# A change to a kernel

A Trainium2 kernel in Tile. Each change is traced through the code before it is run; then its result is given, and at the end why.

## The inputs

The reference program's inputs, by name, type and shape:

~~~text
x: float32 [32, 64, 256]
cond_1024: float32 [32, 256]
L0_cond_Wx: float32 [256, 1024]
L0_cond_Wh: float32 [256, 1024]
L0_cond_b: float32 [1024]
L0_ffn_k0: bool [512, 1024]
L0_ffn_k1: bool [1024, 1024]
L0_ffn_k2: bool [1024, 256]
L0_ffn_s0: float32 []
L0_ffn_s1: float32 []
L0_ffn_s2: float32 []
~~~

## The kernel

This version passes the check below.

~~~python
from collections import deque
from contextlib import ExitStack
import concourse.bass as bass
import concourse.tile as tile
from concourse import mybir
from concourse.bass import ts
from concourse._compat import with_exitstack
F32 = mybir.dt.float32
F32R = mybir.dt.float32r
U8 = mybir.dt.uint8
AF = mybir.ActivationFunctionType
ALU = mybir.AluOpType
PSUM = bass.MemoryType.PSUM
@with_exitstack
def lstm_ffn(ctx: ExitStack, tc: tile.TileContext, x, cond, wx_d, wh_d, b_d, k0_d, k1_d, k2_d, s0_d, s1_d, s2_d, out):
    nc = tc.nc
    P = 128
    N, T, D = x.shape
    H = cond.shape[1]
    G = 4 * H
    NQ = 4
    HQ = H // NQ
    F0 = k0_d.shape[1]
    F1 = k1_d.shape[1]
    FC0, FC1 = F0 // P, F1 // P
    NM = G // P
    SB = 16
    NB = T // SB
    TB = SB * N
    SH = 4
    PER_STEP = 12
    const = ctx.enter_context(tc.tile_pool(name="const", bufs=1))
    xpool = ctx.enter_context(tc.tile_pool(name="x", bufs=4))
    gpool = ctx.enter_context(tc.tile_pool(name="xg", bufs=NB))
    apool = ctx.enter_context(tc.tile_pool(name="act", bufs=22))
    hpool = ctx.enter_context(tc.tile_pool(name="hist", bufs=2))
    cell = ctx.enter_context(tc.tile_pool(name="cell", bufs=2))
    opool = ctx.enter_context(tc.tile_pool(name="o", bufs=2))
    upool = ctx.enter_context(tc.tile_pool(name="bits", bufs=4))
    ps_g = ctx.enter_context(tc.tile_pool(name="ps_g", bufs=2, space=PSUM))
    ps_f = ctx.enter_context(tc.tile_pool(name="ps_f", bufs=4, space=PSUM))
    ps_o = ctx.enter_context(tc.tile_pool(name="ps_o", bufs=2, space=PSUM))
    ctx.enter_context(tc.manual_schedule())
    def act(shape, dtype, name):
        return apool.tile(shape, dtype, tag="act", name=name)
    xq = {}
    def load_x(i, half, engines):
        t = xq[i, half] = xpool.tile([P, SB // 2, HQ], F32, tag="x", name=f"x{i}_{half}")
        t0 = i * SB + half * (SB // 2)
        for q in range(NQ):
            engines[q % len(engines)].dma_start(
                out=t[q * N : (q + 1) * N], in_=x[:, t0 : t0 + SB // 2, ts(q, HQ)]
            )
    wx_rows = wx_d.rearrange("(q b j) g -> q j b g", q=NQ, b=2)
    wxf = []
    def load_wx(g, engine):
        t = act([P, 2, H], F32, f"wx{g}")
        for q in range(NQ):
            engine.dma_start(out=t[q * 32 : (q + 1) * 32], in_=wx_rows[q, :, :, ts(g, H)])
        wxf.append(t)
    load_wx(0, nc.gpsimd)
    load_x(0, 0, [nc.sync])
    load_x(0, 1, [nc.scalar, nc.sync])
    for g in range(1, 4):
        load_wx(g, nc.scalar)
    b_raw = const.tile([P, 32], F32, name="b_raw")
    nc.vector.memset(b_raw, 0.0)
    b_rows = b_d.rearrange("(g q b j) -> q g b j", g=4, q=NQ, b=2)
    for q in range(NQ):
        nc.gpsimd.dma_start(out=b_raw[q * 32 : q * 32 + NM], in_=b_rows[q])
    bias = const.tile([P, 32], F32, name="bias")
    load_x(1, 0, [nc.sync])
    load_x(1, 1, [nc.sync])
    h_first = const.tile([P, HQ], F32, name="h_first")
    for q in range(NQ):
        nc.gpsimd.dma_start(out=h_first[q * N : (q + 1) * N, :], in_=cond[:, ts(q, HQ)])
    wh = const.tile([P, 2, G], F32, name="wh")
    wh_rows = wh_d.rearrange("(q b j) g -> q j b g", q=NQ, b=2)
    for q in range(NQ):
        nc.sync.dma_start(out=wh[q * 32 : (q + 1) * 32], in_=wh_rows[q])
    scales = []
    for i, s_d in enumerate((s0_d, s1_d, s2_d)):
        s = const.tile([P, 1], F32, name=f"s{i}")
        nc.gpsimd.dma_start(out=s, in_=s_d.partition_broadcast(P))
        scales.append(s)
    sgn2, nsgn2, nsgn = [], [], []
    for i, s in enumerate(scales[:2]):
        g2 = const.tile([P, 1], F32, name=f"sgn2_{i}")
        nc.gpsimd.tensor_scalar(g2, s, 0.0, 4.0, ALU.is_ge, ALU.mult)
        nc.gpsimd.tensor_scalar(g2, g2, -2.0, 0.0, ALU.add, ALU.add)
        gn2 = const.tile([P, 1], F32, name=f"nsgn2_{i}")
        nc.gpsimd.tensor_scalar(gn2, g2, -1.0, 0.0, ALU.mult, ALU.add)
        gn = const.tile([P, 1], F32, name=f"nsgn_{i}")
        nc.gpsimd.tensor_scalar(gn, g2, -0.5, 0.0, ALU.mult, ALU.add)
        sgn2.append(g2)
        nsgn2.append(gn2)
        nsgn.append(gn)
    total = const.tile([P, 1], F32, name="total")
    nc.gpsimd.tensor_tensor(total, scales[0], sgn2[0], ALU.mult)
    nc.gpsimd.tensor_tensor(total, total, scales[1], ALU.mult)
    nc.gpsimd.tensor_tensor(total, total, sgn2[1], ALU.mult)
    nc.gpsimd.tensor_tensor(total, total, scales[2], ALU.mult)
    w0 = const.tile([P, 2, F0], F32R, name="w0")
    w1 = const.tile([P, FC0, F1], F32R, name="w1")
    w2 = const.tile([P, 2, FC1, P], F32R, name="w2")
    minus1 = const.tile([P, 1], F32, name="minus1")
    nc.gpsimd.memset(minus1, -1.0)
    k0_rows = k0_d.rearrange("(s q b j) g -> s b q j g", s=2, q=NQ, b=2)
    k1_rows = k1_d.rearrange("(k p) f -> k p f", p=P)
    k2_rows = k2_d.rearrange("(k p) f -> p k f", p=P)
    bits = {}
    def load_bits(i):
        if i >= 4 + FC0 + 2:
            return
        t = bits[i] = upool.tile([P, 1024], U8, tag="bits", name=f"bits{i}")
        if i < 4:
            for q in range(NQ):
                nc.sync.dma_start(out=t[q * 32 : (q + 1) * 32], in_=k0_rows[i % 2, i // 2, q])
        elif i < 4 + FC0:
            nc.sync.dma_start(out=t, in_=k1_rows[i - 4])
        else:
            nc.sync.dma_start(out=t.rearrange("p (k f) -> p k f", k=4), in_=k2_rows[:, ts(i - 4 - FC0, 4), :])
    def make_w0(k):
        for half in range(2):
            cols = ts(half, F0 // 2)
            tmp = act([P, F0 // 2], F32, f"w0t{k}{half}")
            nc.scalar.activation(tmp, bits[2 * k][:, cols], AF.Identity, scale=sgn2[0])
            nc.vector.scalar_tensor_tensor(
                w0[:, k, cols], bits[2 * k + 1][:, cols], nsgn2[0], tmp, ALU.mult, ALU.add
            )
            if half:
                load_bits(2 * k + 4)
                load_bits(2 * k + 5)
            yield
    def make_w1(k):
        nc.scalar.activation(w1[:, k, :], bits[4 + k], AF.Identity, bias=nsgn[1], scale=sgn2[1])
        load_bits(8 + k)
        yield
    def make_w2(k):
        for m in range(2):
            nc.scalar.activation(
                w2[:, m, ts(k, 4)].rearrange("p k (q j) -> p k q j", q=NQ),
                bits[4 + FC0 + k].rearrange("p (k q m j) -> p m k q j", k=4, q=NQ, m=2)[:, m],
                AF.Identity,
                bias=minus1,
                scale=2.0,
            )
            yield
    wxh, wxl = [], []
    def split_wx(g):
        hi = act([P, 2, 2, P], F32R, f"wxh{g}")
        lo = act([P, 2, 2, P], F32R, f"wxl{g}")
        for k in range(2):
            src = wxf[g][:, k, :].rearrange("p (q b j) -> p b q j", q=NQ, b=2)
            nc.scalar.copy(hi[:, k].rearrange("p b (q j) -> p b q j", q=NQ), src)
            nc.vector.tensor_tensor(
                lo[:, k].rearrange("p b (q j) -> p b q j", q=NQ),
                src,
                hi[:, k].rearrange("p b (q j) -> p b q j", q=NQ),
                ALU.subtract,
            )
        wxh.append(hi)
        wxl.append(lo)
    xT = {}
    def split_x(i):
        parts = [(act([P, TB], F32R, f"xh{i}_{k}"), act([P, TB], F32R, f"xl{i}_{k}")) for k in range(2)]
        xT[i] = parts
        for half in range(2):
            full = act([P, SB // 2, 2, N], F32, f"xT{i}_{half}")
            nc.vector.transpose(
                full.rearrange("p t b n -> p (t b n)"), xq[i, half].rearrange("p t j -> p (t j)")
            )
            for k in range(2):
                hi, lo = (p[:, ts(half, TB // 2)].rearrange("p (t n) -> p t n", n=N) for p in parts[k])
                nc.scalar.copy(hi, full[:, :, k, :])
                nc.vector.tensor_tensor(lo, full[:, :, k, :], hi, ALU.subtract)
            yield
    xg = {}
    def x_block(i):
        out_t = xg[i] = gpool.tile([P, SB, G // NQ], F32, tag="xg", name=f"xg{i}")
        for m in range(NM):
            g, b = divmod(m, 2)
            p = ps_f.tile([P, TB], F32, tag="pf", name=f"px{i}_{m}")
            n = 0
            for k in range(2):
                xh, xl = xT[i][k]
                for w, a in ((wxh, xh), (wxh, xl), (wxl, xh), (wxl, xl)):
                    nc.tensor.matmul(p, w[g][:, k, b, :], a, start=(n == 0), stop=(n == 7))
                    n += 1
                    if n < 8:
                        yield
            tmp = act([P, TB], F32, f"xb{i}_{m}")
            nc.scalar.activation(tmp, p, AF.Identity, bias=bias[:, m : m + 1])
            nc.vector.transpose(out_t[:, :, ts(m, 32)], tmp.rearrange("p (t n) -> p t n", n=N))
            yield
    wh_q = wh.rearrange("p k (g q j) -> p k q g j", g=4, q=NQ)
    hist, hparts = {}, {}
    def gates_from_h(t, hT):
        g = ps_g.tile([P, 4, HQ], F32, tag="gates", name=f"gates{t}")
        for k in range(2):
            for q in range(NQ):
                nc.tensor.matmul(
                    g[q * N : (q + 1) * N],
                    hT[:, k, :],
                    wh_q[:, k, q],
                    start=(k == 0),
                    stop=(k == 1),
                    skip_group_check=True,
                )
        return g
    def cell_step(t, g, c):
        a = cell.tile([P, 4, HQ], F32, tag="a", name=f"a{t}")
        nc.vector.tensor_tensor(
            a.rearrange("p g j -> p (g j)"), g.rearrange("p g j -> p (g j)"), xg[t // SB][:, t % SB, :], ALU.add
        )
        sig = cell.tile([P, 3, HQ], F32, tag="sig", name=f"sig{t}")
        nc.scalar.activation(sig, a[:, 0:3, :], AF.Sigmoid)
        cand = cell.tile([P, HQ], F32, tag="cand", name=f"cand{t}")
        nc.scalar.activation(cand, a[:, 3, :], AF.Tanh)
        kept = cell.tile([P, HQ], F32, tag="kept", name=f"kept{t}")
        nc.vector.tensor_mul(kept, sig[:, 1, :], c)
        new = cell.tile([P, HQ], F32, tag="new", name=f"new{t}")
        nc.vector.tensor_mul(new, sig[:, 0, :], cand)
        c = cell.tile([P, HQ], F32, tag="c", name=f"c{t}")
        nc.vector.tensor_add(c, kept, new)
        th = cell.tile([P, HQ], F32, tag="th", name=f"th{t}")
        nc.scalar.activation(th, c, AF.Tanh)
        h = cell.tile([P, HQ], F32, tag="h", name=f"h{t}")
        nc.vector.tensor_mul(h, sig[:, 2, :], th)
        i, s = divmod(t, SH)
        if s == 0:
            hist[i] = hpool.tile([P, 2, SH * N], F32, tag="hist", name=f"hist{i}")
        hT = hist[i][:, :, ts(s, N)]
        nc.vector.transpose(hT, h.rearrange("p (b j) -> p b j", b=2))
        return c, hT
    def split_h(i):
        b, s = divmod(i, SB // SH)
        if s == 0:
            hparts[b] = (
                hpool.tile([P, 2, TB], F32R, tag="hhi", name=f"hhi{b}"),
                hpool.tile([P, 2, TB], F32R, tag="hlo", name=f"hlo{b}"),
            )
        hi, lo = (p[:, :, ts(s, SH * N)] for p in hparts[b])
        full = hist.pop(i)
        nc.scalar.copy(hi, full)
        nc.vector.tensor_tensor(lo, full, hi, ALU.subtract)
    def evict(p, name):
        hi, lo = act([P, TB], F32R, f"{name}h"), act([P, TB], F32R, f"{name}l")
        nc.scalar.activation(hi, p, AF.Relu)
        nc.vector.scalar_tensor_tensor(lo, p, 0.0, hi, ALU.max, ALU.subtract)
        return hi, lo
    def ffn_block(b):
        hi, lo = hparts.pop(b)
        a0 = []
        for m in range(FC0):
            p = ps_f.tile([P, TB], F32, tag="pf", name=f"p0_{b}_{m}")
            for n, (k, a) in enumerate(((0, hi), (0, lo), (1, hi), (1, lo))):
                nc.tensor.matmul(p, w0[:, k, ts(m, P)], a[:, k, :], start=(n == 0), stop=(n == 3))
                if n < 3:
                    yield
            a0.append(evict(p, f"a0_{b}_{m}"))
            yield
        for half in range(2):
            load_x(b, half, [nc.sync])
        po = [ps_o.tile([P, TB], F32, tag="po", name=f"po{b}_{m}") for m in range(2)]
        a1 = {}
        def layer2(k):
            for m in range(2):
                for n in range(2):
                    nc.tensor.matmul(
                        po[m],
                        w2[:, m, k],
                        a1[k][n],
                        start=(k == 0 and n == 0),
                        stop=(k == FC1 - 1 and n == 1),
                    )
                    yield
            del a1[k]
        p1 = {}
        order = [(m, k) for ks in (range(0, 6), range(6, FC0)) for m in (0, 1) for k in ks]
        order += [(m, k) for m in range(2, FC1) for k in range(FC0)]
        for m, k in order:
            if k == 0:
                p1[m] = ps_f.tile([P, TB], F32, tag="pf", name=f"p1_{b}_{m}")
            for n in range(2):
                nc.tensor.matmul(
                    p1[m],
                    w1[:, k, ts(m, P)],
                    a0[k][n],
                    start=(k == 0 and n == 0),
                    stop=(k == FC0 - 1 and n == 1),
                )
                if not (k == FC0 - 1 and n == 1):
                    yield
            if k == FC0 - 1:
                a1[m] = evict(p1.pop(m), f"a1_{b}_{m}")
                yield
                if m >= 2:
                    yield from layer2(m - 2)
        yield from layer2(FC1 - 2)
        yield from layer2(FC1 - 1)
        for half in range(2):
            o = opool.tile([P, SB // 2, 2, 32], F32, tag="o", name=f"o{b}_{half}")
            for m in range(2):
                nc.vector.transpose(
                    o[:, :, m, :], po[m][:, ts(half, TB // 2)].rearrange("p (t n) -> p t n", n=N)
                )
            o = o.rearrange("p t m j -> p t (m j)")
            nc.vector.scalar_tensor_tensor(o, o, total, xq[b, half], ALU.mult, ALU.add)
            t0 = b * SB + half * (SB // 2)
            for q in range(NQ):
                nc.sync.dma_start(out=out[:, t0 : t0 + SB // 2, ts(q, HQ)], in_=o[q * N : (q + 1) * N])
    warm = const.tile([P, 2], F32, name="warm")
    nc.vector.memset(warm, 0.0)
    nc.scalar.activation(warm[:, 1:], warm[:, :1], AF.Sigmoid)
    split0 = split_x(0)
    next(split0)
    split_wx(0)
    next(split0)
    for _ in split0:
        pass
    nc.vector.transpose(bias, b_raw)
    hT = const.tile([P, 2, N], F32, name="hT_first")
    c = cell.tile([P, HQ], F32, tag="c", name="c_first")
    nc.vector.memset(c, 0.0)
    for n, _ in enumerate(x_block(0)):
        if n % 16 == 4 and n < 48:
            split_wx(n // 16 + 1)
        if n == 55:
            for _ in split_x(1):
                pass
    nc.vector.transpose(hT, h_first.rearrange("p (b j) -> p b j", b=2))
    def fill():
        for i in range(1, NB):
            yield from x_block(i)
        for b in range(NB):
            yield from ffn_block(b)
    def chores():
        load_x(2, 0, [nc.sync])
        load_x(2, 1, [nc.sync])
        for i in range(4):
            load_bits(i)
        yield
        yield
        yield
        yield
        yield from split_x(2)
        for k in range(2):
            yield from make_w0(k)
        load_x(3, 0, [nc.sync])
        load_x(3, 1, [nc.sync])
        for k in range(4):
            yield from make_w1(k)
        yield from split_x(3)
        for k in range(4, FC0):
            yield from make_w1(k)
        for k in range(2):
            yield from make_w2(k)
    work, chore = fill(), chores()
    for _ in range(8):
        next(work)
    for t in range(T):
        g = gates_from_h(t, hT)
        c, hT = cell_step(t, g, c)
        if t % SH == 0 and t:
            split_h(t // SH - 1)
        quota = 11 if t <= SB else PER_STEP
        for n in range(quota):
            if n in (3, 9):
                next(chore, None)
            next(work, None)
    split_h(T // SH - 1)
    for _ in work:
        pass
_INS = [
    "x", "cond_1024", "L0_cond_Wx", "L0_cond_Wh", "L0_cond_b",
    "L0_ffn_k0", "L0_ffn_k1", "L0_ffn_k2", "L0_ffn_s0", "L0_ffn_s1", "L0_ffn_s2",
]
def kernel(**inputs):
    import numpy as _np
    import concourse.bacc as _bacc
    import concourse.tile as _tile
    from concourse import mybir as _mybir
    from concourse.bass_utils import run_bass_kernel_spmd as _run
    nc = _bacc.Bacc("TRN2", target_bir_lowering=False, num_devices=1)
    arrays, args = {}, []
    for name in _INS:
        a = _np.ascontiguousarray(inputs[name])
        arrays[f"in_{name}_dram"] = a
        args.append(nc.dram_tensor(f"in_{name}_dram", a.shape, _mybir.dt.from_np(a.dtype), kind="ExternalInput").ap())
    x = inputs["x"]
    args.append(nc.dram_tensor("out_dram", x.shape, _mybir.dt.float32, kind="ExternalOutput").ap())
    with _tile.TileContext(nc) as tc:
        lstm_ffn(tc, *args)
    r = _run(nc, [arrays], core_ids=[0])
    return r.results[0]["out_dram"]
~~~

## The check

Each version is built for the chip and then run in the instruction-level simulator with its race detector on. The run must end, and the outputs must be finite and agree with the reference within bounds. A version can fail by a data race, a semaphore race, a deadlock, NaN or inf, wrong values, a read of memory that it has not written, or a refusal by the build. The simulator fills memory that was never written with NaN and refuses most reads of bytes that still belong to an earlier tile. Tile gives a tile its slot at its first write; tiles of one tag take their slots in the order in which the code first writes them, while other ready work may be reordered; a deadlock over slots is found when the kernel is built.

## Change 1, to the kernel above

~~~diff
--- before.py
+++ after.py
@@ -29,6 +29,7 @@
     TB = SB * N
     SH = 4
     PER_STEP = 12
+    LAG = SB + 1
     const = ctx.enter_context(tc.tile_pool(name="const", bufs=1))
     xpool = ctx.enter_context(tc.tile_pool(name="x", bufs=4))
     gpool = ctx.enter_context(tc.tile_pool(name="xg", bufs=NB))
@@ -53,24 +54,30 @@
             )
     wx_rows = wx_d.rearrange("(q b j) g -> q j b g", q=NQ, b=2)
     wxf = []
-    def load_wx(g, engine):
+    def load_wx(g, engines):
         t = act([P, 2, H], F32, f"wx{g}")
         for q in range(NQ):
-            engine.dma_start(out=t[q * 32 : (q + 1) * 32], in_=wx_rows[q, :, :, ts(g, H)])
+            engines[q % len(engines)].dma_start(out=t[q * 32 : (q + 1) * 32], in_=wx_rows[q, :, :, ts(g, H)])
         wxf.append(t)
-    load_wx(0, nc.gpsimd)
-    load_x(0, 0, [nc.sync])
-    load_x(0, 1, [nc.scalar, nc.sync])
-    for g in range(1, 4):
-        load_wx(g, nc.scalar)
     b_raw = const.tile([P, 32], F32, name="b_raw")
     nc.vector.memset(b_raw, 0.0)
+    warm = const.tile([P, 2], F32, name="warm")
+    nc.vector.memset(warm, 0.0)
+    load_wx(0, [nc.gpsimd])
+    load_x(0, 0, [nc.sync, nc.scalar])
+    load_x(0, 1, [nc.sync, nc.scalar])
+    nc.scalar.activation(warm[:, 1:], warm[:, :1], AF.Sigmoid)
     b_rows = b_d.rearrange("(g q b j) -> q g b j", g=4, q=NQ, b=2)
     for q in range(NQ):
         nc.gpsimd.dma_start(out=b_raw[q * 32 : q * 32 + NM], in_=b_rows[q])
     bias = const.tile([P, 32], F32, name="bias")
-    load_x(1, 0, [nc.sync])
-    load_x(1, 1, [nc.sync])
+    for g in range(1, 4):
+        load_wx(g, [nc.sync])
+    scales = []
+    for i, s_d in enumerate((s0_d, s1_d, s2_d)):
+        s = const.tile([P, 1], F32, name=f"s{i}")
+        nc.gpsimd.dma_start(out=s, in_=s_d.partition_broadcast(P))
+        scales.append(s)
     h_first = const.tile([P, HQ], F32, name="h_first")
     for q in range(NQ):
         nc.gpsimd.dma_start(out=h_first[q * N : (q + 1) * N, :], in_=cond[:, ts(q, HQ)])
@@ -78,11 +85,6 @@
     wh_rows = wh_d.rearrange("(q b j) g -> q j b g", q=NQ, b=2)
     for q in range(NQ):
         nc.sync.dma_start(out=wh[q * 32 : (q + 1) * 32], in_=wh_rows[q])
-    scales = []
-    for i, s_d in enumerate((s0_d, s1_d, s2_d)):
-        s = const.tile([P, 1], F32, name=f"s{i}")
-        nc.gpsimd.dma_start(out=s, in_=s_d.partition_broadcast(P))
-        scales.append(s)
     sgn2, nsgn2, nsgn = [], [], []
     for i, s in enumerate(scales[:2]):
         g2 = const.tile([P, 1], F32, name=f"sgn2_{i}")
@@ -120,18 +122,16 @@
             nc.sync.dma_start(out=t, in_=k1_rows[i - 4])
         else:
             nc.sync.dma_start(out=t.rearrange("p (k f) -> p k f", k=4), in_=k2_rows[:, ts(i - 4 - FC0, 4), :])
-    def make_w0(k):
-        for half in range(2):
-            cols = ts(half, F0 // 2)
-            tmp = act([P, F0 // 2], F32, f"w0t{k}{half}")
-            nc.scalar.activation(tmp, bits[2 * k][:, cols], AF.Identity, scale=sgn2[0])
-            nc.vector.scalar_tensor_tensor(
-                w0[:, k, cols], bits[2 * k + 1][:, cols], nsgn2[0], tmp, ALU.mult, ALU.add
-            )
-            if half:
-                load_bits(2 * k + 4)
-                load_bits(2 * k + 5)
-            yield
+    def make_w0(k, half):
+        cols = ts(half, F0 // 2)
+        tmp = act([P, F0 // 2], F32, f"w0t{k}{half}")
+        nc.scalar.activation(tmp, bits[2 * k][:, cols], AF.Identity, scale=sgn2[0])
+        nc.vector.scalar_tensor_tensor(
+            w0[:, k, cols], bits[2 * k + 1][:, cols], nsgn2[0], tmp, ALU.mult, ALU.add
+        )
+        if half:
+            load_bits(2 * k + 4)
+            load_bits(2 * k + 5)
     def make_w1(k):
         nc.scalar.activation(w1[:, k, :], bits[4 + k], AF.Identity, bias=nsgn[1], scale=sgn2[1])
         load_bits(8 + k)
@@ -146,53 +146,52 @@
                 scale=2.0,
             )
             yield
-    wxh, wxl = [], []
-    def split_wx(g):
-        hi = act([P, 2, 2, P], F32R, f"wxh{g}")
-        lo = act([P, 2, 2, P], F32R, f"wxl{g}")
+    xT = {}
+    def turn_x(i, half):
+        full = act([P, SB // 2, 2, N], F32, f"xT{i}_{half}")
+        nc.vector.transpose(
+            full.rearrange("p t b n -> p (t b n)"), xq[i, half].rearrange("p t j -> p (t j)")
+        )
+        xT[i, half] = full
+    wx = []
+    def order_wx(g):
+        t = act([P, 2, 2, P], F32, f"wxo{g}")
         for k in range(2):
-            src = wxf[g][:, k, :].rearrange("p (q b j) -> p b q j", q=NQ, b=2)
-            nc.scalar.copy(hi[:, k].rearrange("p b (q j) -> p b q j", q=NQ), src)
-            nc.vector.tensor_tensor(
-                lo[:, k].rearrange("p b (q j) -> p b q j", q=NQ),
-                src,
-                hi[:, k].rearrange("p b (q j) -> p b q j", q=NQ),
-                ALU.subtract,
-            )
-        wxh.append(hi)
-        wxl.append(lo)
-    xT = {}
-    def split_x(i):
-        parts = [(act([P, TB], F32R, f"xh{i}_{k}"), act([P, TB], F32R, f"xl{i}_{k}")) for k in range(2)]
-        xT[i] = parts
-        for half in range(2):
-            full = act([P, SB // 2, 2, N], F32, f"xT{i}_{half}")
-            nc.vector.transpose(
-                full.rearrange("p t b n -> p (t b n)"), xq[i, half].rearrange("p t j -> p (t j)")
-            )
-            for k in range(2):
-                hi, lo = (p[:, ts(half, TB // 2)].rearrange("p (t n) -> p t n", n=N) for p in parts[k])
-                nc.scalar.copy(hi, full[:, :, k, :])
-                nc.vector.tensor_tensor(lo, full[:, :, k, :], hi, ALU.subtract)
-            yield
+            nc.scalar.copy(
+                t[:, k].rearrange("p b (q j) -> p b q j", q=NQ),
+                wxf[g][:, k, :].rearrange("p (q b j) -> p b q j", q=NQ, b=2),
+            )
+        wx.append(t)
     xg = {}
     def x_block(i):
         out_t = xg[i] = gpool.tile([P, SB, G // NQ], F32, tag="xg", name=f"xg{i}")
         for m in range(NM):
             g, b = divmod(m, 2)
-            p = ps_f.tile([P, TB], F32, tag="pf", name=f"px{i}_{m}")
-            n = 0
-            for k in range(2):
-                xh, xl = xT[i][k]
-                for w, a in ((wxh, xh), (wxh, xl), (wxl, xh), (wxl, xl)):
-                    nc.tensor.matmul(p, w[g][:, k, b, :], a, start=(n == 0), stop=(n == 7))
-                    n += 1
-                    if n < 8:
-                        yield
+            p = ps_f.tile([P, 2, SB // 2, N], F32, tag="pf", name=f"px{i}_{m}")
+            for half in range(2):
+                for k in range(2):
+                    nc.tensor.matmul(
+                        p[:, half], wx[g][:, k, b, :], xT[i, half][:, :, k, :], start=(k == 0), stop=(k == 1), skip_group_check=True
+                    )
+                    if not (half and k):
+                        yield 2
             tmp = act([P, TB], F32, f"xb{i}_{m}")
-            nc.scalar.activation(tmp, p, AF.Identity, bias=bias[:, m : m + 1])
-            nc.vector.transpose(out_t[:, :, ts(m, 32)], tmp.rearrange("p (t n) -> p t n", n=N))
-            yield
+            nc.scalar.activation(
+                tmp, p.rearrange("p h t n -> p (h t n)"), AF.Identity, bias=bias[:, m : m + 1]
+            )
+            on_vector(
+                lambda out_t=out_t, m=m, tmp=tmp: nc.vector.transpose(
+                    out_t[:, :, ts(m, 32)], tmp.rearrange("p (t n) -> p t n", n=N)
+                )
+            )
+            yield 2
+    vector_queue = deque()
+    def on_vector(f):
+        vector_queue.append(f)
+    def flush_vector(n=None):
+        while vector_queue and n != 0:
+            vector_queue.popleft()()
+            n = None if n is None else n - 1
     wh_q = wh.rearrange("p k (g q j) -> p k q g j", g=4, q=NQ)
     hist, hparts = {}, {}
     def gates_from_h(t, hT):
@@ -213,6 +212,7 @@
         nc.vector.tensor_tensor(
             a.rearrange("p g j -> p (g j)"), g.rearrange("p g j -> p (g j)"), xg[t // SB][:, t % SB, :], ALU.add
         )
+        flush_vector()
         sig = cell.tile([P, 3, HQ], F32, tag="sig", name=f"sig{t}")
         nc.scalar.activation(sig, a[:, 0:3, :], AF.Sigmoid)
         cand = cell.tile([P, HQ], F32, tag="cand", name=f"cand{t}")
@@ -247,8 +247,23 @@
     def evict(p, name):
         hi, lo = act([P, TB], F32R, f"{name}h"), act([P, TB], F32R, f"{name}l")
         nc.scalar.activation(hi, p, AF.Relu)
-        nc.vector.scalar_tensor_tensor(lo, p, 0.0, hi, ALU.max, ALU.subtract)
+        on_vector(lambda: nc.vector.scalar_tensor_tensor(lo, p, 0.0, hi, ALU.max, ALU.subtract))
         return hi, lo
+    def output(b, po, parts, engines):
+        n = SB // parts
+        for part in range(parts):
+            o = opool.tile([P, n, 2, 32], F32, tag="o", name=f"o{b}_{part}")
+            for m in range(2):
+                nc.vector.transpose(o[:, :, m, :], po[m][:, ts(part, n * N)].rearrange("p (t n) -> p t n", n=N))
+                yield
+            o = o.rearrange("p t m j -> p t (m j)")
+            s0 = part * n % (SB // 2)
+            res = xq[b, part * 2 // parts][:, s0 : s0 + n]
+            nc.vector.scalar_tensor_tensor(o, o, total, res, ALU.mult, ALU.add)
+            t0 = b * SB + part * n
+            for q in range(NQ):
+                engines[q % len(engines)].dma_start(out=out[:, t0 : t0 + n, ts(q, HQ)], in_=o[q * N : (q + 1) * N])
+            yield
     def ffn_block(b):
         hi, lo = hparts.pop(b)
         a0 = []
@@ -257,25 +272,28 @@
             for n, (k, a) in enumerate(((0, hi), (0, lo), (1, hi), (1, lo))):
                 nc.tensor.matmul(p, w0[:, k, ts(m, P)], a[:, k, :], start=(n == 0), stop=(n == 3))
                 if n < 3:
-                    yield
+                    yield 1
             a0.append(evict(p, f"a0_{b}_{m}"))
-            yield
+            yield 1
+        flush_vector()
         for half in range(2):
             load_x(b, half, [nc.sync])
         po = [ps_o.tile([P, TB], F32, tag="po", name=f"po{b}_{m}") for m in range(2)]
         a1 = {}
-        def layer2(k):
+        def layer2(ks):
             for m in range(2):
-                for n in range(2):
-                    nc.tensor.matmul(
-                        po[m],
-                        w2[:, m, k],
-                        a1[k][n],
-                        start=(k == 0 and n == 0),
-                        stop=(k == FC1 - 1 and n == 1),
-                    )
-                    yield
-            del a1[k]
+                for k in ks:
+                    for n in range(2):
+                        nc.tensor.matmul(
+                            po[m],
+                            w2[:, m, k],
+                            a1[k][n],
+                            start=(k == 0 and n == 0),
+                            stop=(k == FC1 - 1 and n == 1),
+                        )
+                        yield 1
+            for k in ks:
+                del a1[k]
         p1 = {}
         order = [(m, k) for ks in (range(0, 6), range(6, FC0)) for m in (0, 1) for k in ks]
         order += [(m, k) for m in range(2, FC1) for k in range(FC0)]
@@ -291,44 +309,44 @@
                     stop=(k == FC0 - 1 and n == 1),
                 )
                 if not (k == FC0 - 1 and n == 1):
-                    yield
+                    yield 1
             if k == FC0 - 1:
+                flush_vector()
                 a1[m] = evict(p1.pop(m), f"a1_{b}_{m}")
-                yield
-                if m >= 2:
-                    yield from layer2(m - 2)
-        yield from layer2(FC1 - 2)
-        yield from layer2(FC1 - 1)
-        for half in range(2):
-            o = opool.tile([P, SB // 2, 2, 32], F32, tag="o", name=f"o{b}_{half}")
-            for m in range(2):
-                nc.vector.transpose(
-                    o[:, :, m, :], po[m][:, ts(half, TB // 2)].rearrange("p (t n) -> p t n", n=N)
-                )
-            o = o.rearrange("p t m j -> p t (m j)")
-            nc.vector.scalar_tensor_tensor(o, o, total, xq[b, half], ALU.mult, ALU.add)
-            t0 = b * SB + half * (SB // 2)
-            for q in range(NQ):
-                nc.sync.dma_start(out=out[:, t0 : t0 + SB // 2, ts(q, HQ)], in_=o[q * N : (q + 1) * N])
-    warm = const.tile([P, 2], F32, name="warm")
-    nc.vector.memset(warm, 0.0)
-    nc.scalar.activation(warm[:, 1:], warm[:, :1], AF.Sigmoid)
-    split0 = split_x(0)
-    next(split0)
-    split_wx(0)
-    next(split0)
-    for _ in split0:
-        pass
+                yield 1
+                if m >= 2 and m < FC1 - 1:
+                    yield from layer2([m - 2])
+        yield from layer2([FC1 - 3])
+        yield from layer2([FC1 - 2])
+        flush_vector()
+        yield from layer2([FC1 - 1])
+        if b < NB - 1:
+            outputs.append(output(b, po, 2, [nc.sync]))
+        else:
+            for _ in output(b, po, 4, [nc.sync, nc.scalar]):
+                pass
+    outputs = deque()
+    turn_x(0, 0)
     nc.vector.transpose(bias, b_raw)
+    turn_x(0, 1)
+    order_wx(0)
+    order_wx(1)
+    for i in range(4):
+        load_bits(i)
+    load_x(1, 0, [nc.sync])
+    load_x(1, 1, [nc.sync])
     hT = const.tile([P, 2, N], F32, name="hT_first")
     c = cell.tile([P, HQ], F32, tag="c", name="c_first")
     nc.vector.memset(c, 0.0)
     for n, _ in enumerate(x_block(0)):
-        if n % 16 == 4 and n < 48:
-            split_wx(n // 16 + 1)
-        if n == 55:
-            for _ in split_x(1):
-                pass
+        if n % 4 == 3:
+            flush_vector()
+            if n // 4 in (0, 2):
+                order_wx(2 + n // 8)
+            if n // 4 in (3, 4, 5, 6):
+                make_w0(*divmod(n // 4 - 3, 2))
+    turn_x(1, 0)
+    turn_x(1, 1)
     nc.vector.transpose(hT, h_first.rearrange("p (b j) -> p b j", b=2))
     def fill():
         for i in range(1, NB):
@@ -338,40 +356,44 @@
     def chores():
         load_x(2, 0, [nc.sync])
         load_x(2, 1, [nc.sync])
-        for i in range(4):
-            load_bits(i)
+        yield from make_w1(0)
+        yield from make_w1(1)
+        turn_x(2, 0)
         yield
+        turn_x(2, 1)
         yield
-        yield
-        yield
-        yield from split_x(2)
-        for k in range(2):
-            yield from make_w0(k)
         load_x(3, 0, [nc.sync])
         load_x(3, 1, [nc.sync])
-        for k in range(4):
+        for k in range(2, 5):
             yield from make_w1(k)
-        yield from split_x(3)
-        for k in range(4, FC0):
+        turn_x(3, 0)
+        yield
+        turn_x(3, 1)
+        yield
+        for k in range(5, FC0):
             yield from make_w1(k)
         for k in range(2):
             yield from make_w2(k)
     work, chore = fill(), chores()
-    for _ in range(8):
-        next(work)
+    first = (NB - 1) * NM * 8
+    done = 0
     for t in range(T):
         g = gates_from_h(t, hT)
         c, hT = cell_step(t, g, c)
-        if t % SH == 0 and t:
-            split_h(t // SH - 1)
-        quota = 11 if t <= SB else PER_STEP
-        for n in range(quota):
-            if n in (3, 9):
-                next(chore, None)
-            next(work, None)
-    split_h(T // SH - 1)
-    for _ in work:
-        pass
+        next(chore, None)
+        if outputs and next(outputs[0], "end") == "end":
+            outputs.popleft()
+        goal = (t + 1) * first // LAG if t < LAG else first + (t + 1 - LAG) * PER_STEP
+        while done < goal:
+            done += next(work)
+            if len(vector_queue) > 1:
+                flush_vector(1)
+        if t % SH == SH - 1:
+            split_h(t // SH)
+    for n, _ in enumerate(work):
+        flush_vector()
+        if outputs and n % 4 == 0 and next(outputs[0], "end") == "end":
+            outputs.popleft()
 _INS = [
     "x", "cond_1024", "L0_cond_Wx", "L0_cond_Wh", "L0_cond_b",
     "L0_ffn_k0", "L0_ffn_k1", "L0_ffn_k2", "L0_ffn_s0", "L0_ffn_s1", "L0_ffn_s2",
~~~

### Trace

1. Hunks in diff order.
- `LAG = SB + 1`: a pacing constant.
- Prologue: `load_wx` takes an engine list; x0, wx1..3, the scales and `warm` move; x1 loads later (tags `x`, `act`, pool `const`).
- `make_w0(k, half)`: a plain call, no longer a generator.
- `split_wx`/`split_x` become `order_wx`/`turn_x`, with F32 tiles of tag `act`.
- `x_block`: plain F32 matmuls into two halves of a `pf` bank; the transpose is deferred.
- `vector_queue`, `on_vector`, `flush_vector`: deferred Vector work, including the `lo` write in `evict`.
- `output` becomes a generator; `ffn_block` flushes and queues outputs (tags `po`, `o`, `x`).
- Startup, `chores` and the main loop are repaced; `split_h` runs at t%4==3.

2. Sizes. `q * N` over 128 partitions gives N=32. The (q b j) split gives H=D=256, HQ=64, G=1024, NM=8. `load_x(3, …)` fits NB=4, so T=64. `bits` [P,1024] gives F0=F1=1024 and FC0=FC1=8. TB=512. Every `act` tile is 2048 B (`wxo` is 2*2*128*4, `xT` is 8*2*32*4), so the pool does not grow. PSUM stays 2+4+2 = 8 banks, since `px` [P,2,8,32] is 2 KiB.

3. Prologue. Does anything read before its writer? `warm` is memset before the Sigmoid. `b_raw` is memset before its four DMAs, and the bias transpose follows them. `scales` are loaded before `sgn2`. `turn_x(0, 0)` follows the x0 loads. Bits 0..3 are loaded before `x_block(0)` reaches `make_w0`. Closed.

4. `order_wx` and `turn_x` layout. The transpose sends partition 32q+n, column 64t+32b+j to partition 32q+j, column (t,b,n). So `xT[i, half][:, :, k, :]` is [128,8,32] with contraction rows (q,j) at b=k, matching `wxf[g][:, k, :]` from `wx_rows[q]`. The reordered columns (b, q j) are those the former `hi` tile had. Both operands are F32, as in `gates_from_h`. Replacing four F32R products by one F32 product keeps the value.

5. Two groups in one bank: does the second `start` lose half 0? The issue order is half0 k0(start), k1, half1 k0(start), k1. The Trainium skill's PSUM page says a first matmul clears the bits of the whole bank across its quadrants but leaves unwritten bytes' data. Half 0 already has both addends and receives no later matmul, so its data survives. The ACT read covers both halves after all four matmuls. `skip_group_check=True` is set. Closed by loop order: `half` is outer.

6. `x_block(0)` loop. It has 32 yields, four per m. At n=3 `order_wx(2)` runs; at n=11 it is 2+11//8 = 3. The weights with g=2 are first read at m=4 and g=3 at m=6. `wx[0]` and `wx[1]` precede the loop. At n=15,19,23,27 the `make_w0` arguments are (0,0),(0,1),(1,0),(1,1). Bits 4,5 load once bits 0,1 have been read, and 6,7 after 2,3. The flush at n=31 writes the last slice of xg0. Does `turn_x(1)` follow the x1 load? Yes, both loads precede the loop.

7. Pacing. `first` = 3*8*8 = 192, and each m yields 4*2 = 8, so the three x blocks total 192. The goal is 11 at t=0, 67 at t=5, 135 at t=11 and 192 at t=16.
- `chores` takes one step per t: w1(0) and w1(1) at t=0,1; `turn_x(2, …)` at t=2,3; load x3 and w1(2..4) at t=4..6; `turn_x(3, …)` at t=7,8; w1(5..7) at t=9..11; w2 at t=12..15.
- Block 2 starts above 64 units, at t=5, after t=3. Block 3 starts above 128, at t=11, after t=8.
- xg1 is complete in code by about t=6 and is read at t=16. The last transpose of xg3 is flushed by the t=17 `cell_step`, for a read at t=48.
- x2 takes the x0 slots and x3 the x1 slots, each already turned.

8. FFN start against `split_h`. An ffn block yields 32+128+32 = 192. Block 0 resumes at t=17; `done` is exactly 192 at t=16, so the generator rests on its last x yield. `split_h(3)` ran at the end of t=15. Block 1 begins at t=33 after `split_h(7)` at t=31, and block 2 at t=49 after t=47. At t=63 the goal is 756, so block 3 starts after the loop, after `split_h(15)`. hhi2 is first written at t=35, long after block 0's layer 0. Every `hparts.pop(b)` finds four complete parts.

9. Deferred `lo`: can a matmul be written before it? Layer 0 ends with `flush_vector()` before layer 1 reads `a0[k][1]`. In layer 1 the flush at `k == FC0 - 1` precedes the new evict, so at m=2 `a1[0]` and `a1[1]` are complete before `layer2([0])`. Likewise at m=7 `a1[6]` is flushed. `layer2([5])` and `layer2([6])` follow, then `flush_vector()`, then `layer2([7])`. The lambda closes over locals of one `evict` call, and the `x_block` lambda binds its values by default argument. Closed.

10. Slots of `act` and `pf`. The peak is 16 `a0` tiles plus three `a1` pairs: at m=2, 16+6 = 22; `layer2([0])` then frees two before m=3 allocates. At m=7 the pairs are 5, 6 and 7, again 22. Does another `act` tile live on then? The last `xb` is flushed at t=17, wxo and xT end with block 3 of x, and w0t tiles ended in startup. The exact 22 holds. A late `lo` is written before the next `hi`, because the flush precedes `evict`. In `pf`, at most one item stays queued after `flush_vector(1)`, so p1[0], p1[1], p1[2] make at most three of four.

11. Deferred output against `po` and `x`. Block 0's tail runs at the first `next(work)` of t=33 and appends the generator. Its transposes come at t=34, 35, 37, 38. Block 1's `layer2([0])` starts with its 81st unit, overall 465; t=38 ends at 456, so it falls in t=39. The `po` reads precede the overwrite by one step. Block 1's output runs t=50..54, against unit 657 at t=55. Block 2's output is appended at n=12 after the loop and is through with `po` at n=28; block 3 overwrites at n=92. The x pair that block 2 reloads belonged to block 0, whose output ended by t=39. Closed by those counts.

12. Final output with four parts: n=4, `s0` is 0,4,0,4 and the x half is 0,0,1,1. Column slices of 128 cover 512. DMA rows t0 = 48,52,56,60 cover the block. `o` reuses its two slots after the DMAs already written in code. No queue entry remains, since the last evict is flushed before `layer2([7])`.

13. Cross-engine cycles. Each slot's last accessor is written in code before the next owner's first write (steps 10 and 11), so no wait points forward in code order, and the deferred Vector work waits only on earlier work.

14. Weighing. No fault was found. The riskiest new access is block 1's first `po` write at t=39 against the deferred transposes, closed by `if outputs and next(outputs[0], "end") == "end"` running once per step, last `po` read at t=38. Next is the exact count of 22 in `act`. The forecast is a pass.

Verdict before the run: it passes the check (chance of passing: 88 in 100).

### Result

The version passed the check.

## Why change 1 passed

A near version deadlocked:

~~~text
DeadlockException: Deadlock detected!
Tile po3_0_3243 (needed by I-3308, InstMatmult from kernel.py::287) is waiting for a slot of tag 'po' of pool 'ps_o' (bufs=2); all of that tag's slots are held by po2_0_2621, po2_1_2622.
If the tiles on a line above must be live at the same time, raise bufs= for their tag or give some of them another tag.
  line 416, in kernel: with _tile.TileContext(nc) as tc:
~~~

From that version to this one:

~~~diff
--- before.py
+++ after.py
@@ -391,9 +391,8 @@
         if t % SH == SH - 1:
             split_h(t // SH)
-    for _ in work:
+    for n, _ in enumerate(work):
         flush_vector()
-    while outputs:
-        for _ in outputs.popleft():
-            pass
+        if outputs and n % 4 == 0 and next(outputs[0], "end") == "end":
+            outputs.popleft()
 _INS = [
     "x", "cond_1024", "L0_cond_Wx", "L0_cond_Wh", "L0_cond_b",
~~~

The place that could most easily break is the reuse of the two `po` slots once `output` is a deferred generator. The rule, from the message and Tile's slot handling: `ps_o` has `bufs=2`, so block b+1's first `po` matmul waits for block b's transposes, the last readers of `po`; under `tc.manual_schedule()` they must be written before it, or at least before any Vector work that waits, directly or not, on Tensor work written behind it.

Inside the time loop, `if outputs and next(outputs[0], "end") == "end"` advances the output once per step. Block 2's output is appended only after that loop, while `for n, _ in enumerate(work)` drains the rest. There the line under `n % 4 == 0` advances it: its transposes are written within 17 trips of its being queued, and block 3's first `layer2([0])` matmul comes only after 32 layer-0 units and 48 layer-1 units of that block.

The near version drained `outputs` only after `for _ in work` had finished. Block 3's matmul was then written while block 2's readers were still to come. The message shows this: `po3_0_3243` waits, and the slots are held by `po2_0_2621` and `po2_1_2622`. The Tensor queue waits for slots whose release depends on later Vector work, which itself comes after block 3 in the code.

On a chip. No chip run of this version is shown, and a pass in the simulator leaves that open.

The trace in hindsight. Step 11 decided it, with the post-loop count for block 2. Recounting: 756 units at t=63 leaves 12 of block 2's 192, so it is appended at n=12, its four transposes are written at n=12, 16, 24 and 28, and block 3's first `po` matmul comes at n=92. Step 14 names block 1's write at t=39 as the riskiest access; the closer call in the near version was block 3's, which step 11 also covers. One sentence of step 10 is too wide: that a late `lo` is written before the next `hi` holds in layer 1, where `flush_vector()` stands before `evict`. Layer 0 has no such flush, and in the time loop `if len(vector_queue) > 1:` leaves one entry queued, so there the next `hi` can be written first; the `flush_vector()` after layer 0 still writes every `lo` before layer 1 reads it. In step 11, t=50..54 covers block 1's `po` reads only; its last addition and stores come at t=55. The result settles the open doubts on the exact 22 `act` slots and the one-step margin before t=39.

To carry over. When the last reads of a tile are moved into a deferred queue or generator and `tc.manual_schedule()` fixes the order, check at every loop that allocates the tile of that tag which needs its slot, the drain after the main loop included, that the queue is advanced past those reads before that tile's first write.
